# A change to a kernel

A Trainium2 kernel in raw Bass. Each change is traced through the code before it is run; then its result is given, and at the end why.

## The inputs

From the reference program:

~~~python
kernel_name = 'mk_decoder_preln_d1_seqx_r4_526f86'
~~~

The reference program's inputs, by name, type and shape:

~~~text
x: float32 [4, 512, 512]
ctx_2048: float32 [4, 512, 512]
L0_attn_Wq: float32 [512, 512]
L0_attn_Wk: float32 [128, 512]
L0_attn_Wv: float32 [128, 512]
L0_attn_Wo: float32 [512, 512]
L0_ffn_w_gate: float32 [2048, 512]
L0_ffn_w_up: float32 [2048, 512]
L0_ffn_w_down: float32 [512, 2048]
~~~

## The kernel

This version passes the check below. Parts that the changes do not touch are left out, as marked.

~~~python
import numpy as np
import concourse.bass as bass
from concourse import mybir
from contextlib import ExitStack
F32 = mybir.dt.float32
F32R = mybir.dt.float32r
BF16 = mybir.dt.bfloat16
ALU = mybir.AluOpType
ACT = mybir.ActivationFunctionType
AX = mybir.AxisListType
P = 128
BATCH, SEQ, DIM = 4, 512, 512
TOKENS = BATCH * SEQ
TILES = TOKENS // P
TPB = SEQ // P
KD = DIM // P
HEADS, GROUPS, HDIM = 32, 8, 16
GSZ = HEADS // GROUPS
XHEADS, XROWS = 8, 64
FF = 2048
# ... lines 21 to 27 left out
UNROLL = 4
# ... lines 29 to 110 left out
def split_maxima(nc, dve, st, keep, i):
# ... lines 112 to 115 left out
    if due(32 * (j // st.RING)):
        dve.wait_ge(keep["m_in"][j % st.RING], 32 * (j // st.RING))
# ... lines 118 to 121 left out
def load_stacks(sp, st, scr, keep, i):
# ... lines 123 to 130 left out
    for qpart, count in ((0, 3), (1, 2), (2, 1)):
        rows = slice(first * HDIM, (first + count) * HDIM)
        src = scr["qp"][qpart, bass.ds(DIM * b + st.HEADROWS * g, st.HEADROWS), :].rearrange("(r j) c -> r (j c)", r=HDIM)
        sp.dma_start(qs[rows, s, :, :].rearrange("p j c -> p (j c)"),
                     src.unsqueeze(1).broadcast_to([HDIM, count, GSZ * SEQ])).then_inc(keep["stacks_in"][s], 16)
        sp.dma_start(ks[rows, s, :], scr["kp"][0:count, bass.ds(P * b + HDIM * g, HDIM), :]
                     .rearrange("s r c -> r s c")).then_inc(keep["stacks_in"][s], 16)
        first += count
def load_maxima(sp, st, keep, j):
    sp.wait_ge(keep["p1_used"], st.use[j + 1, st.TURN] + 1)
    for part in range(2):
        sp.dma_start(keep["qs"][STACK + part:STACK + part + 1, j % st.RING, :, :].rearrange("p j c -> p (j c)"),
                     keep["mrow"][:, j % st.RING, part, :]).then_inc(keep["m_in"][j % st.RING], 16)
def place_attention(nc, ctx, keep, st):
    at = {}
    def here(name, shape, dt=F32):
        at[name] = -(-nc.sbuf_base // 32) * 32
        keep[name] = ctx.enter_context(nc.sbuf_tensor(f"b_{name}", shape, dt))
    for name in ("wg", "tok"):
        at[name] = keep["at"][name]
# ... lines 151 to 157 left out
    over("parts", [P, DIM // P + 1, 3, SEQ], at["wg"], BF16)
    over("wst", [P, 3, FF], at["wg"] + 15 * KB)
    over("rest", [P, 2, SEQ], at["wg"] + 39 * KB)
    over("vts", [P, SEQ], at["wg"] + 43 * KB)
    W = DIM + 2 * P
    over("wraw", [P, KD, W], at["tok"])
    over("x", [P, TPB, DIM], at["tok"] + 12 * KB)
    over("absjunk", [P, 2, FF], at["tok"] + 20 * KB, BF16)
    over("junk", [P, 2 * st.EARLY_BANKS, SEQ], at["tok"] + 28 * KB, BF16)
    over("xhi", [P, 2, KD, SEQ], at["probs"], F32R)
    over("xlo", [P, 2, KD, SEQ], at["probs"] + 16 * KB, F32R)
    over("xn", [P, TPB, DIM], at["probs"] + 32 * KB)
    over("whi", [P, KD, W], at["junk"], F32R)
    over("wlo", [P, KD, W], at["wst"], F32R)
# ... lines 172 to 176 left out
def attention(nc, io, scr, keep):
    st = Steps()
    with ExitStack() as ctx:
        place_attention(nc, ctx, keep, st)
        projections = project_qkv(nc, ctx, io, scr, keep, st)
        heads = self_attention(nc, ctx, io, scr, keep, st)
# ... lines 183 to 203 left out
def project_qkv(nc, ctx, io, scr, keep, st):
# ... lines 205 to 218 left out
    tr = [t[:].rearrange("p (k c) -> p k c", k=KD) for t in keep["a_tr"]]
    tr_first = tr + [t[:].rearrange("p (k c) -> p k c", k=KD) for t in keep["p1_early"]]
# ... lines 221 to 238 left out
    x_d = io["x"].rearrange("(b t p) c -> b p t c", b=BATCH, p=P)
    ffn_d = [io[n] for n in ("w_gate", "w_up", "w_down")]
# ... lines 241 to 248 left out
    def sync(sp):
        for t in range(TPB):
            sp.dma_start(x[:, t, :], x_d[0, :, t, :]).then_inc(x0_in[t], 16)
        for name, at, n in (("wk", DIM, P), ("wq", 0, DIM), ("wv", DIM + P, P)):
            sp.dma_start(wraw[:, :, at:at + n], io[name].rearrange("(k p) n -> p k n", p=P)).then_inc(w_in[name], 16)
        def load_ffn(b, w):
            if due(3 * b + w - 2):
                sp.wait_ge(abs_done, 3 * b + w - 2)
            sp.dma_start(wst[:, w, :], ffn_d[w][:, bass.ds(FF * b, FF)]).then_inc(wst_in[w], 16)
# ... lines 258 to 260 left out
        def store_parts(b, n):
# ... lines 262 to 265 left out
            dst = scr["kp"][:, bass.ds(P * b, P), :] if t == K_TILE else scr["qp"][:, bass.ds(DIM * b + P * t, P), :]
# ... lines 267 to 270 left out
        for b in range(BATCH):
# ... lines 272 to 290 left out
            elif b == 2:
                sp.wait_ge(w_split, len(TILE_ORDER))
                sp.dma_start(wraw[:, :, 0:DIM], io["wo"].rearrange("(k p) n -> p k n", p=P)).then_inc(wof_in, 16)
# ... lines 294 to 297 left out
    def gpsimd(pool):
# ... lines 299 to 346 left out
        pool.dma_start(scr["qp"][:, bass.ds(DIM * (BATCH - 1) + P * t, P), :].rearrange("s r c -> r s c"),
# ... lines 348 to 497 left out
    def tensor(pe):
# ... lines 499 to 504 left out
        def turn(b, t):
# ... lines 506 to 508 left out
            for k in range(KD):
# ... lines 510 to 516 left out
        def tile(b, idx):
# ... lines 518 to 530 left out
            for k in range(KD):
                for wp, xp in ((whi, xhi), (whi, xlo), (wlo, xhi)):
                    last = nc.tensor.matmul(bank, wp[:, k, columns(t)], xp[:, b % 2, k, :], start=n == 0, stop=n == 3 * KD - 1)
# ... lines 534 to 574 left out
def self_attention(nc, ctx, io, scr, keep, st):
# ... lines 576 to 582 left out
    at = [GSZ * sum(width[:kb]) for kb in range(TPB)]
# ... lines 584 to 588 left out
    p1_full, p1_used, m_in = keep["p1_full"], keep["p1_used"], keep["m_in"]
# ... lines 590 to 601 left out
    def pblock(s, kb):
        return probs[:, s, at[kb]:at[kb] + GSZ * width[kb]].rearrange("p (j w) -> p j w", j=GSZ)
# ... lines 604 to 613 left out
    def gpsimd(pool):
        weights = (("w_gate", keep["wg"]), ("w_up", keep["wu"]), ("w_down", keep["wd"]))
        PARTS = KD * FF // PART
        def load(t):
# ... lines 618 to 621 left out
            pool.dma_start(wst[:, t % st.RAW, :], io[weights[t // PARTS][0]][:, bass.ds(PART * (t % PARTS), PART)]).then_inc(wst_in[t % FETCH], 16)
# ... lines 623 to 687 left out
    def tensor(pe):
# ... lines 689 to 691 left out
        for i in range(st.EARLY_STEPS, LAST):
# ... lines 693 to 700 left out
            def second_scores(n):
# ... lines 702 to 705 left out
                if n == 0:
                    pe.wait_ge(m_in[s], 32 * (j2 // st.RING + 1))
# ... lines 708 to 744 left out
def rest_of_layer(nc, io, scr, keep, out):
    H = XROWS
    RUNS = DIM // H
# ... lines 748 to 751 left out
    PSLOTS, QSLOTS, LSLOTS = 5, 4, 3
    NB = FF // 512
    with ExitStack() as ctx:
        m = Store(nc, ctx, "r", keep["semaphores"])
        tok = keep["tok"]
        SLOT = 4 * KD * DIM
        def placed(name, shape, dt=F32):
            at = -(-nc.sbuf_base // 32) * 32
            return m.sb(name, shape, dt), at
        def over(name, shape, at, dt=F32):
            return nc.alloc_sbuf_tensor_at(f"r_{name}", shape, dt, offset=at)
# ... lines 763 to 765 left out
        probs, probs_at = placed("probs", [P, PSLOTS, KD, DIM])
        k2, k2_at = placed("k2", [P, 2, DIM])
        ql = m.sb("ql", [P, LSLOTS, DIM], F32R)
        mrows = m.sb("mrows", [P, 2, DIM], F32R); unit = m.sb("unit", [P, P], F32R)
        vt = m.sb("vt", [P, UNROLL, KD, H])
        halves = m.sb("halves", [P, 2, DIM]); total = m.sb("total", [P, UNROLL, DIM])
        mx = m.sb("mx", [P, 2, H // 2]); mt = m.sb("mt", [P, 2, H // 2])
        den = m.sb("den", [P, DIM]); few = m.sb("few", [2 * RUNS, 2, H]); inv = m.sb("inv", [2 * RUNS, 2, H])
        rden = m.sb("rden", [P, DIM]); y = m.sb("y", [P, UNROLL, DIM])
        stats = m.sb("stats", [P, 2, 6]); mv = m.sb("mv", [P, 2, 2]); rstd = m.sb("rstd", [P, 2]); shift = m.sb("shift", [P, 2]); veps = m.sb("veps", [P, 2])
        zn = over("zn", [P, 2, DIM], k2_at); zq = m.sb("zq", [P, 2, DIM], BF16); zt = m.sb("zt", [P, 2, KD, P], BF16)
        hi = over("hi", [P, 2, KD, P], probs_at, F32R); lo = over("lo", [P, 2, KD, P], probs_at + SLOT // 2, F32R)
# ... lines 778 to 781 left out
        ht = [over(f"ht{k}", [P, KF, P], at, BF16) for k, at in enumerate((kh_at, kh_at + 2 * KF * P))]
# ... lines 783 to 786 left out
        SBANKS = 4
        p1 = [m.ps(f"p1{k}", [P, DIM]) for k in range(BANKS)]
        p2 = [m.ps(f"p2{k}", [P, DIM]) for k in range(SBANKS)]
        pn = m.ps("pn", [P, DIM])
        tr = [p2[0][:].rearrange("p (k c) -> p k c", k=KD), p2[1][:].rearrange("p (k c) -> p k c", k=KD)]
        pj = [p2[2], pn]
        pg, pu, pf, ptr = p1[0:2], p2[0:3], [pn, p2[3]], p1[2][:].bitcast(BF16).rearrange("p (k c) -> p k c", k=2 * KD)
        x_in, stored = m.sems("x_in"), m.sems("stored")
        C = {n: m.sem("c_" + n) for n in ("turned", "hi", "lo", "projected", "x1", "stat", "aggr", "veps", "rstd", "normed", "xh", "xl")}
        k_in, qh_in, ql_in, m_in, vt_in = m.sems("k_in", 2), m.sems("qh_in"), m.sems("ql_in", LSLOTS), m.sems("m_in", 2), m.sems("vt_in", 2)
        padded = m.sem("padded")
        kh_done, kl_done = m.sem("kh_done"), m.sem("kl_done")
        p1_full, p1_used = m.sem("p1_full"), m.sem("p1_used")
        scores, p2_used, halved, summed, weighted = (m.sem(s) for s in ("scores", "p2_used", "halved", "summed", "weighted"))
        mt_done = m.sem("mt_done")
        first_total, second_total = m.sem("first_total"), m.sem("second_total")
        few_in, inv_done, inv_out, rden_in = (m.sem(s) for s in ("few_in", "inv_done", "inv_out", "rden_in"))
        y_kept, y_done, x2_done = m.sem("y_kept"), m.sem("y_done"), m.sem("x2_done")
        y_out = m.sems("y_out")
        S = {n: m.sem("f_" + n) for n in ("veps", "ix", "stat", "aggr", "rstd", "xscale", "factors", "xr", "xq", "gate", "up", "silu",
                                          "prod", "hpart", "hscale", "fh", "cd", "hr", "hq", "down", "y", "x_turned", "zt", "h_turned", "ht")}
        block = ctx.enter_context(nc.Block())
        C_LAST, D_LAST, E_LAST = TILES + 3, HEADS_X + 12, TILES + 4
        HELD = TILES - 3
        D_FIRST, D_BESIDE = 3, 2
        E_FIRST = 2
        E_BESIDE = {HEADS_X + 4 + k: E_FIRST + k for k in range(D_LAST - HEADS_X - 4)}
        def in_turn(attend_output, early, seam, attend_context, first_tokens, feed, behind=0):
            for c in range(C_LAST - D_BESIDE):
                attend_output(c)
                early(c)
            seam()
            for i in range(D_FIRST + D_BESIDE, D_LAST):
                attend_context(i)
                first_tokens(i)
                if i - behind in E_BESIDE:
                    feed(E_BESIDE[i - behind])
            for i in range(E_FIRST + len(E_BESIDE) - behind, E_LAST):
                feed(i)
        KEYS_AT, KEYS_LOW_AT = {6: 0, 10: 1}, {12: 0}
        STEP = KD
        BLOCKS_AT = {8: (1, 0), 10: (1, 1), 12: (2, 0), 14: (2, 1)}
        TURN_AT = TILES
        def unit_of(j, n):
            return j // 2, n % 2, 2 * (j % 2) + n // 2
        p1_use, p2_use = {}, {}
        for i in range(1, D_LAST):
            for n in range(STEP):
                if 0 <= i - 1 < HEADS_X:
                    p1_use["f", i, n] = len(p1_use)
            for n in range(STEP):
                if 0 <= i - 4 < HEADS_X:
                    p2_use["s", i - 4, n] = len(p2_use)
            if i >= 8 and i % 2 == 0 and (i - 8) // 2 < PAIRS:
                p2_use["sum", (i - 8) // 2] = len(p2_use)
        P1_USES, P2_USES = len(p1_use), p2_use["s", HEADS_X - 1, STEP - 1] + 1
        LATE_SUMS, LAST_SUM_BODY = PAIRS - 2, E_FIRST + 2
        def p1_bank(*key):
            return p1[p1_use[key] % BANKS]
        def p2_bank(*key):
            return p2[SBANKS - 1] if key[0] == "sum" and key[1] >= LATE_SUMS else p2[p2_use[key] % SBANKS]
        def pair_due(i, behind):
            s = i - behind
            return s // 2 if s >= 0 and s % 2 == 0 and s < HEADS_X else None
        @block.sync
        def _(sp):
            def load_context_rows(p):
                sp.dma_start(k2[:, p % 2, :], io["ctx"][P * p:P * (p + 1), :]).then_inc(k_in[p % 2], 16)
            def load_query_rows(p):
                sp.wait_ge(stored[p % UNROLL], 32 * (p // UNROLL + 1))
                if due(STEP * 2 * (p - QSLOTS + 1)):
                    sp.wait_ge(scores, STEP * 2 * (p - QSLOTS + 1))
                sp.dma_start(qh[:, p % QSLOTS, :].bitcast(F32), scr["xh"][P * p:P * (p + 1), :]).then_inc(qh_in[p % UNROLL], 16)
            def load_query_low(p):
                if due(STEP * 2 * (p - LSLOTS + 1)):
                    sp.wait_ge(scores, STEP * 2 * (p - LSLOTS + 1))
                sp.dma_start(ql[:, p % LSLOTS, :].bitcast(F32), scr["xl"][P * p:P * (p + 1), :]).then_inc(ql_in[p % LSLOTS], 16)
            def load_maxima(p):
                sp.wait_ge(mt_done, p + 1)
                if p == 0:
# ... lines 867 to 877 stand in the diff
                        if due(j - UNROLL + 1):
                            sp.wait_ge(C["x1"], j - UNROLL + 1)
                        sp.dma_start(o_in[:, j % UNROLL, :], io["x"][P * j:P * (j + 1), :]).then_inc(x_in[j % UNROLL], 16)
                j = i - 3
                if 0 <= j < TILES:
                    sp.wait_ge(C["xl"], j + 1)
                    for name, tile in (("xh", xh), ("xl", xl)):
                        sp.dma_start(scr[name][P * j:P * (j + 1), :], tile[:, j % UNROLL, :].bitcast(F32)).then_inc(stored[j % UNROLL], 16)
            def early(c):
                if c == 4:
                    load_context_rows(0)
                    load_context_rows(1)
                elif c == 5:
                    load_query_rows(0)
                elif c == 7:
                    load_query_low(0)
                    load_query_rows(1)
                elif c == 10:
                    load_query_low(1)
                    load_query_rows(2)
                elif c == 13:
                    sp.wait_ge(kl_done, 1)
                    load_context_rows(2)
            def attend_context(i):
                p = pair_due(i, 3)
                if p is not None:
                    load_maxima(p)
                p = pair_due(i, -1)
                if p is not None and p >= 3:
                    sp.wait_ge(kl_done, p - 1)
                    load_context_rows(p)
                p = pair_due(i, -2)
                if p is not None and p >= 3:
                    load_query_rows(p)
                p = pair_due(i, 1)
                if p is not None and p >= 2:
                    load_query_low(p)
                p = pair_due(i, 3)
# ... lines 916 to 924 stand in the diff
                    sp.dma_start(scr["inv"][2 * RUNS * p:2 * RUNS * (p + 1), :], inv[:, p % 2, :]).then_inc(inv_out, 16)
                p = pair_due(i, 12)
                if p is not None:
                    sp.wait_ge(inv_out, 16 * (p + 1))
                    if due(p):
                        sp.wait_ge(y_done, p)
                    for a in range(2):
                        at = RUNS * (2 * p + a)
                        sp.dma_start(rden[a * H:(a + 1) * H, :], scr["inv"][at:at + RUNS, :].rearrange("r c -> (r c)")
                                     .unsqueeze(0).broadcast_to([H, DIM])).then_inc(rden_in, 16)
            def feed(i):
                j = i - 4
                if 0 <= j < TILES:
                    sp.wait_ge(S["y"], j + 1)
                    sp.dma_start(out[P * j:P * (j + 1), :], res[:, j % UNROLL, :]).then_inc(y_out[j % UNROLL], 16)
            def first_tokens(i):
                pass
            def seam():
                attend_context(3)
                attend_output(C_LAST - 2)
                attend_output(C_LAST - 1)
                attend_context(4)
            in_turn(attend_output, early, seam, attend_context, first_tokens, feed, behind=1)
            for s in range(UNROLL):
                sp.wait_ge(y_out[s], 16 * (TILES // UNROLL))
        @block.gpsimd
        def _(pool):
            nc.gpsimd.memset(mrows[:].bitcast(F32), 0.0)
            nc.gpsimd.memset(mx[:], 0.0)
            nc.gpsimd.memset(unit[:].bitcast(F32), 0.0).then_inc(padded, 1)
            pool.wait_ge(padded, 1)
            nc.gpsimd.memset(unit[0:1, :].bitcast(F32), -1.0)
            nc.gpsimd.memset(unit[H:H + 1, :].bitcast(F32), -1.0).then_inc(padded, 1)
            pool.wait_ge(padded, 2)
            def deviation(sems, i):
                s = i % 2
                pool.wait_ge(sems["aggr"], i + 1)
                pool.sem_inc(keep["pool_passed"], 1)
                nc.gpsimd.tensor_scalar(veps[:, s:s + 1], mv[:, s, 1:2], LN_EPS, None, ALU.add).then_inc(sems["veps"], 1)
                pool.wait_ge(sems["veps"], i + 1)
                nc.gpsimd.tensor_tensor(rstd[:, s:s + 1], veps[:, s:s + 1], keep["minus_half"][:, 0:1], ALU.pow).then_inc(sems["rstd"], 1)
            def attend_output(i):
                j = i - 1
                if 0 <= j < TILES:
                    s = j % 2
                    c = slice(s, s + 1)
                    pool.wait_ge(C["aggr"], j + 1)
                    pool.sem_inc(keep["pool_passed"], 1)
                    nc.gpsimd.tensor_scalar(veps[:, c], mv[:, s, 1:2], LN_EPS, None, ALU.add).then_inc(C["veps"], 1)
                    pool.wait_ge(C["veps"], 2 * j + 1)
                    if due(j - 1):
                        pool.wait_ge(C["normed"], j - 1)
                    nc.gpsimd.tensor_tensor(rstd[:, c], veps[:, c], keep["minus_half"][:, 0:1], ALU.pow).then_inc(C["veps"], 1)
                    pool.wait_ge(C["veps"], 2 * j + 2)
                    nc.gpsimd.tensor_scalar(shift[:, c], mv[:, s, 0:1], rstd[:, c], -1.0, ALU.mult, ALU.mult).then_inc(C["rstd"], 1)
            def early(c):
                pass
            def attend_context(i):
                j = i - 6
                if 0 <= j < HEADS_X:
                    p, a = j // 2, j % 2
                    if a == 0:
                        pool.wait_ge(p2_used, p2_use["s", 2 * p + 1, STEP - 1] + 1)
                        if due(p):
                            pool.wait_ge(second_total, p)
                    else:
                        pool.wait_ge(first_total, p + 1)
                    slot = 2 * (p % 2) + a
                    nc.gpsimd.tensor_tensor(halves[:], probs[:, slot, 0:2, :], probs[:, slot, 2:4, :], ALU.add).then_inc(halved, 1)
                    if a == 0:
                        pool.wait_ge(halved, j + 1)
                        if due(p - 1):
                            pool.wait_ge(summed, p - 1)
                        nc.gpsimd.tensor_tensor(total[:, slot, :], halves[:, 0, :], halves[:, 1, :], ALU.add).then_inc(first_total, 1)
                p = pair_due(i, 13)
                if p is not None:
                    pool.wait_ge(y_done, p + 1)
                    nc.gpsimd.tensor_tensor(tok[:, p, :], y[:, p % UNROLL, :], tok[:, p, :], ALU.add).then_inc(x2_done, 1)
            def round_tokens(j):
                s = j % 2
# ... lines 1005 to 1034 left out
        def _(act):
# ... lines 1036 to 1065 left out
            def attend_context(i):
# ... lines 1067 to 1089 left out
                if p is not None:
# ... lines 1091 to 1093 left out
                    for a in range(2):
                        act.dma_start(few[a * RUNS:(a + 1) * RUNS, p % 2, :],
                                      den[a * H:a * H + 1, :].rearrange("o (r c) -> o r c", r=RUNS)).then_inc(few_in, 16)
# ... lines 1097 to 1128 left out
                    nc.scalar.activation(silu[:, n % 2, :], pg[g % len(pg)][:], ACT.Silu, scale=cg[:, j % 3:j % 3 + 1]).then_inc(S["silu"], 1)
                def quantised_products(n):
                    j = i - 3
                    if not 0 <= j < TILES:
                        return
                    half = slice(n * FF // 2, (n + 1) * FF // 2)
                    act.wait_ge(S["hr"], 2 * j + n + 1)
                    if due(2 * (j - 2) + n + 1):
                        act.wait_ge(S["h_turned"], 2 * (j - 2) + n + 1)
                    nc.scalar.activation(hq[:, j % 2, half], h[:, j % 2, half], ACT.Copy, bias=-MAGIC).then_inc(S["hq"], 1)
                def keep_turned_products(n):
                    j = i - 3
                    if not 0 <= j < TILES:
                        return
                    act.wait_ge(S["h_turned"], 2 * j + n + 1)
                    if due(j - 1):
                        act.wait_ge(S["down"], j - 1)
                    nc.scalar.activation(ht[j % 2][:, n * KF // 2:(n + 1) * KF // 2, :], ptr[:], ACT.Copy).then_inc(S["ht"], 1)
                gate(0)
                quantised_products(0)
                gate(1)
                quantised_products(1)
                keep_turned_products(0)
                gate(2)
                if i == LAST_SUM_BODY:
                    keep_sums(PAIRS - 1)
                quantised(i - 1)
                keep_turned_products(1)
                gate(3)
                keep_turned_tokens(i - 1)
            def keep_turned_tokens(j):
                if not 0 <= j < TILES:
                    return
                act.wait_ge(S["x_turned"], j + 1)
                if due(NB * (j - 1)):
                    act.wait_ge(S["up"], NB * (j - 1))
                nc.scalar.activation(zt[:, j % 2, :, :], ptr[:, 0:KD, :], ACT.Copy).then_inc(S["zt"], 1)
            def first_tokens(i):
                if i == HEADS_X + 3:
                    quantised(0)
                    keep_turned_tokens(0)
            def seam():
                attend_output(C_LAST - 2)
                attend_context(3)
                attend_context(4)
            in_turn(attend_output, early, seam, attend_context, first_tokens, feed)
        @block.vector
        def _(dve):
            def moments(sems, i, source):
                nc.vector.bn_stats(stats[:, i % 2, :], source).then_inc(sems["stat"], 1)
                dve.wait_ge(sems["stat"], i + 1)
                dve.sem_inc(keep["dve_passed"], 1)
                nc.vector.bn_aggr(mv[:, i % 2, :], stats[:, i % 2, :]).then_inc(sems["aggr"], 1)
            def attend_output(i):
                if i < TILES:
                    dve.wait_ge(C["hi"], i + 1)
                    nc.vector.tensor_tensor(lo[:, i % 2, :, :], tr[i % 2], hi[:, i % 2, :, :].bitcast(F32),
                                            ALU.subtract).then_inc(C["lo"], 1)
                j = i - 3
                if 0 <= j < TILES:
                    dve.wait_ge(C["xh"], j + 1)
                    nc.vector.tensor_tensor(xl[:, j % UNROLL, :], xn[:, j % 2, :], xh[:, j % UNROLL, :].bitcast(F32),
                                            ALU.subtract).then_inc(C["xl"], 1)
                j = i - 1
                if 0 <= j < TILES:
                    dve.wait_ge(C["projected"], j + 1)
                    dve.wait_ge(x_in[j % UNROLL], 16 * (j // UNROLL + 1))
                    nc.vector.tensor_tensor(tok[:, j, :], pj[j % 2][:], o_in[:, j % UNROLL, :], ALU.add).then_inc(C["x1"], 1)
                    dve.wait_ge(C["x1"], j + 1)
                    if due(j - 1):
                        dve.wait_ge(C["rstd"], j - 1)
                    moments(C, j, tok[:, j, :])
            def maximum(i, n):
                if not 0 <= i - 1 < HEADS_X:
                    return
                p, a, blk = unit_of(i - 1, n)
                if p1_use["f", i, n] == 0:
                    dve.wait_ge(padded, 1)
                dve.wait_ge(p1_full, p1_use["f", i, n] + 1)
                nc.vector.reduce_max(mx[:, p % 2, KD * a + blk:KD * a + blk + 1], p1_bank("f", i, n)[:], AX.X).then_inc(p1_used, 1)
# ... lines 1209 to 1215 stand in the diff
                if due(STEP * 2 * (p - 1)):
                    dve.wait_ge(scores, STEP * 2 * (p - 1))
                nc.vector.tensor_tensor(kl[:, p % 2, :], k2[:, p % 2, :], kh[:, p % UNROLL, :].bitcast(F32), ALU.subtract).then_inc(kl_done, 1)
            def early(c):
                for first, (i, b) in BLOCKS_AT.items():
                    if c in (first, first + 1):
                        maximum(i, 2 * b + c - first)
                if c in KEYS_LOW_AT:
                    keys_low(KEYS_LOW_AT[c])
                if c == TURN_AT:
                    turn_maxima(0)
            def attend_context(i):
                maximum(i, 0)
                p = pair_due(i, 8)
                if p is not None:
                    dve.wait_ge(halved, 2 * p + 2)
                    if due(p - 1):
                        dve.wait_ge(summed, p - 1)
                    nc.vector.tensor_tensor(total[:, 2 * (p % 2) + 1, :], halves[:, 0, :], halves[:, 1, :], ALU.add).then_inc(second_total, 1)
                maximum(i, 1)
                p = pair_due(i, 10)
                if p is not None:
                    dve.wait_ge(few_in, 32 * (p + 1))
                    if due(p - 1):
                        dve.wait_ge(inv_out, 16 * (p - 1))
                    nc.vector.reciprocal(inv[:, p % 2, :], few[:, p % 2, :]).then_inc(inv_done, 1)
                maximum(i, 2)
                p = pair_due(i, 2)
                if p is not None and p >= 1:
                    keys_low(p)
                maximum(i, 3)
                if p is not None and p >= 1:
                    turn_maxima(p)
                p = pair_due(i, 13)
                if p is not None:
                    dve.wait_ge(rden_in, 32 * (p + 1))
                    dve.wait_ge(y_kept, p + 1)
                    nc.vector.tensor_tensor(y[:, p % UNROLL, :], y[:, p % UNROLL, :], rden[:], ALU.mult).then_inc(y_done, 1)
            def scale_tokens(j):
                s = j % 2
                c, f = slice(s, s + 1), slice(j % 3, j % 3 + 1)
                dve.wait_ge(S["rstd"], j + 1)
                if due(j - 1):
                    dve.wait_ge(S["xq"], j - 1)
                nc.vector.tensor_scalar(zn[:, s, :], tok[:, j, :], mv[:, s, 0:1], rstd[:, c], ALU.subtract, ALU.mult).then_inc(S["xscale"], 1)
                dve.wait_ge(S["xscale"], 3 * j + 1)
                nc.vector.tensor_reduce(amax[:, c], zn[:, s, :], AX.X, ALU.max, apply_absolute_value=True).then_inc(S["xscale"], 1)
                dve.wait_ge(S["xscale"], 3 * j + 2)
                if due(j - 1):
                    dve.wait_ge(S["xr"], j - 1)
                nc.vector.tensor_scalar(sx[:, c], amax[:, c], 1.0 / 127.0, Q_EPS, ALU.mult, ALU.add).then_inc(S["xscale"], 1)
                dve.wait_ge(S["xscale"], 3 * j + 3)
                nc.vector.reciprocal(ix[:, c], sx[:, c]).then_inc(S["ix"], 1)
                nc.vector.tensor_scalar(cg[:, f], sx[:, c], keep["wscale"][:, 0:1], None, ALU.mult)
                nc.vector.tensor_scalar(cu[:, f], sx[:, c], keep["wscale"][:, 1:2], None, ALU.mult).then_inc(S["factors"], 1)
            def token_moments(j):
                dve.wait_ge(x2_done, j + 1)
                moments(S, j, tok[:, j, :])
            def feed(i):
                def product(n):
                    j = i - 2
                    if not 0 <= j < TILES:
                        return
                    g = NB * j + n
                    dve.wait_ge(S["silu"], g + 1)
                    dve.wait_ge(S["up"], g + 1)
                    if n == 0 and due(2 * (j - 1)):
                        dve.wait_ge(S["hq"], 2 * (j - 1))
                    nc.vector.tensor_tensor(h[:, j % 2, n * 512:(n + 1) * 512], pu[g % len(pu)][:], silu[:, n % 2, :],
                                            ALU.mult).then_inc(S["prod"], 1)
                def chunk_max(n):
                    j = i - 2
                    if not 0 <= j < TILES:
                        return
                    dve.wait_ge(S["prod"], NB * j + n + 1)
                    nc.vector.tensor_reduce(hpart[:, j % 2, n:n + 1], h[:, j % 2, n * 512:(n + 1) * 512], AX.X, ALU.max,
                                            apply_absolute_value=True).then_inc(S["hpart"], 1)
                def result(j):
                    if not 0 <= j < TILES:
                        return
# ... lines 1296 to 1311 left out
                j = i - 2
                if 0 <= j < TILES:
                    s = j % 2
                    c = slice(s, s + 1)
                    dve.wait_ge(S["hpart"], NB * (j + 1))
                    nc.vector.tensor_reduce(hmax[:, c], hpart[:, s, :], AX.X, ALU.max).then_inc(S["hscale"], 1)
                    dve.wait_ge(S["hscale"], 4 * j + 1)
                    nc.vector.tensor_scalar(htrue[:, c], hmax[:, c], cu[:, j % 3:j % 3 + 1], 1.0 / 127.0, ALU.mult, ALU.mult).then_inc(S["hscale"], 1)
                    dve.wait_ge(S["hscale"], 4 * j + 2)
                    nc.vector.tensor_scalar(sh[:, c], htrue[:, c], Q_EPS, None, ALU.add).then_inc(S["hscale"], 1)
                    dve.wait_ge(S["hscale"], 4 * j + 3)
                    nc.vector.reciprocal(ih[:, c], sh[:, c]).then_inc(S["hscale"], 1)
                    dve.wait_ge(S["hscale"], 4 * j + 4)
                    if due(2 * (j - 1)):
                        dve.wait_ge(S["hr"], 2 * (j - 1))
                    nc.vector.tensor_scalar(fh[:, c], cu[:, j % 3:j % 3 + 1], ih[:, c], None, ALU.mult).then_inc(S["fh"], 1)
                    nc.vector.tensor_scalar(cd[:, j % UNROLL:j % UNROLL + 1], sh[:, c], keep["wscale"][:, 2:3], None, ALU.mult).then_inc(S["cd"], 1)
                result(i - 4)
                if i < TILES:
                    scale_tokens(i)
            def first_tokens(i):
                if i == 24:
                    token_moments(0)
                elif i == 27:
                    token_moments(1)
                elif i == HEADS_X + 1:
                    scale_tokens(0)
                elif i == HEADS_X + 2:
                    scale_tokens(1)
            def seam():
                attend_context(3)
                attend_output(C_LAST - 2)
                attend_output(C_LAST - 1)
                attend_context(4)
            in_turn(attend_output, early, seam, attend_context, first_tokens, feed)
        @block.tensor
        def _(pe):
            def attend_output(i):
                if i < TILES:
                    if due(i - 1):
                        pe.wait_ge(C["lo"], i - 1)
                    for k in range(KD):
                        last = nc.tensor.transpose(tr[i % 2][:, k, :], tok[:, i, k * P:(k + 1) * P], keep["ident"][:])
                    last.then_inc(C["turned"], 1)
                j = i - 1
                if 0 <= j < TILES:
                    pe.wait_ge(C["lo"], j + 1)
                    if due(j - 1):
                        pe.wait_ge(C["x1"], j - 1)
                    n = 0
                    for k in range(KD):
                        for xp, wp in ((hi, "wo_hi"), (hi, "wo_lo"), (lo, "wo_hi")):
                            last = nc.tensor.matmul(pj[j % 2][:], xp[:, j % 2, k, :], keep[wp][:, k, :], start=n == 0,
                                                    stop=n == 3 * KD - 1)
                            n += 1
                    last.then_inc(C["projected"], 1)
            def first_scores(i, b):
                if not 0 <= i - 1 < HEADS_X:
                    return
                for a in range(2):
                    n = 2 * b + a
                    p, _, blk = unit_of(i - 1, n)
                    if n == 0:
                        pe.wait_ge(qh_in[p % UNROLL], 16 * (p // UNROLL + 1))
                        pe.wait_ge(kh_done, p + 1)
                    if due(p1_use["f", i, n] - BANKS + 1):
                        pe.wait_ge(p1_used, p1_use["f", i, n] - BANKS + 1)
                    rows = slice(a * H, (a + 1) * H)
                    nc.tensor.matmul(p1_bank("f", i, n)[:], qh[rows, p % QSLOTS, blk * P:(blk + 1) * P], kh[rows, p % UNROLL, :],
                                     start=True, stop=True).then_inc(p1_full, 1)
            def early(c):
                if c in BLOCKS_AT:
                    first_scores(*BLOCKS_AT[c])
            def second_scores(j, b):
                if not 0 <= j < HEADS_X:
                    return
                p, _, blk = unit_of(j, 2 * b)
                if b == 0 and j % 2 == 0:
                    if p == 0:
                        pe.wait_ge(C["lo"], TILES)
# ... lines 1392 to 1404 stand in the diff
                        if term == 3:
                            last.then_inc(scores, 1)
            def weigh(p, nb):
                if nb == 0:
                    if due(p):
# ... lines 1410 to 1416 stand in the diff
                                            start=nb == 0, stop=nb == KD - 1, skip_group_check=True)
                if nb == KD - 1:
                    last.then_inc(weighted, 1)
            def sum_probs(p):
                pe.wait_ge(first_total, p + 1)
                pe.wait_ge(second_total, p + 1)
                if p < LATE_SUMS:
                    pe.wait_ge(p2_used, p2_use["sum", p] - SBANKS + 1)
                elif p == LATE_SUMS:
                    pe.wait_ge(p2_used, P2_USES)
                else:
                    pe.wait_ge(p2_used, p2_use["sum", p - 1] + 1)
                for a in range(2):
                    last = nc.tensor.matmul(p2_bank("sum", p)[a * H:(a + 1) * H, :], keep["ones64"][:], total[:, 2 * (p % 2) + a, :], start=True, stop=True)
                last.then_inc(summed, 1)
            def attend_context(i):
                for b in range(2):
                    first_scores(i, b)
                    second_scores(i - 4, b)
                p = pair_due(i, 8)
                if p is not None and p < LATE_SUMS:
                    sum_probs(p)
                p = pair_due(i, 5)
                if p is not None:
                    weigh(p, 0)
                    weigh(p, 1)
                p = pair_due(i, 6)
                if p is not None:
                    weigh(p, 2)
                    weigh(p, 3)
                if i == 2 * LATE_SUMS + 8:
                    sum_probs(LATE_SUMS)
            def feed(i):
                def gate_up(n):
                    j = i - 2
                    if not 0 <= j < TILES:
                        return
                    g = NB * j + n
                    if n == 0:
                        pe.wait_ge(S["zt"], j + 1)
                        if j == 0:
                            pe.wait_ge(p1_used, P1_USES)
                            pe.wait_ge(p2_used, P2_USES)
                    for bank, w, free, full in ((pg, "wg", "silu", "gate"), (pu, "wu", "prod", "up")):
                        if due(g - len(bank) + 1):
                            pe.wait_ge(S[free], g - len(bank) + 1)
                        for k in range(KD):
                            last = nc.tensor.matmul(bank[g % len(bank)][:], zt[:, j % 2, k, :], keep[w][:, k, n * 512:(n + 1) * 512],
                                                    start=k == 0, stop=k == KD - 1)
                        last.then_inc(S[full], 1)
                def turn_products(j, n):
                    if not 0 <= j < TILES:
                        return
                    pe.wait_ge(S["hq"], 2 * j + n + 1)
                    if n == 0 and j + 1 < TILES:
                        pe.wait_ge(S["zt"], j + 2)
                    else:
                        pe.wait_ge(S["ht"], 2 * j + n)
                    for k in range(2 * KD):
                        at = n * FF // 2 + k * P
                        last = nc.tensor.transpose(ptr[:, k, :], hq[:, j % 2, at:at + P], keep["identb"][:])
                    last.then_inc(S["h_turned"], 1)
                def down(j, first=0, count=KF):
                    if not 0 <= j < TILES:
                        return
                    if first == 0:
                        if j == 0:
                            pe.wait_ge(y_kept, PAIRS)
                        elif j == 1:
                            pe.wait_ge(p2_used, p2_use["sum", PAIRS - 1] + 1)
                        else:
                            pe.wait_ge(S["y"], j - 1)
                    for k in range(first, first + count):
                        if k % (KF // 2) == 0:
                            pe.wait_ge(S["ht"], 2 * j + k // (KF // 2) + 1)
                        last = nc.tensor.matmul(pf[j % 2][:], ht[j % 2][:, k, :], keep["wd"][:, k, :], start=k == 0, stop=k == KF - 1)
                    if first + count == KF:
                        last.then_inc(S["down"], 1)
                j = i - 3
                gate_up(0)
# ... lines 1497 to 1511 left out
            def turn_tokens(j):
# ... lines 1513 to 1521 left out
                for k in range(KD):
# ... lines 1523 to 1531 left out
def decoder(nc, io, out):
    scr = {
        "qp": nc.dram_tensor("q_parts", (3, TOKENS, SEQ), BF16).ap(),
        "kp": nc.dram_tensor("k_parts", (3, BATCH * P, SEQ), BF16).ap(),
        "xh": nc.dram_tensor("x1_normed_high", (TOKENS, DIM), F32).ap(),
        "xl": nc.dram_tensor("x1_normed_low", (TOKENS, DIM), F32).ap(),
        "inv": nc.dram_tensor("inverse_sums", (BATCH * XHEADS * DIM // XROWS, XROWS), F32).ap(),
    }
    with ExitStack() as ctx:
# ... lines 1541 to 1550 left out
        keep["parts_out"], keep["stacks_in"], keep["m_in"] = sems("parts_out", DIM // P + 1), sems("stacks_in", Steps.RING), sems("m_in", Steps.RING)
        for name in ("p1_full", "p1_used", "m_high", "last_out"):
            keep[name] = ctx.enter_context(nc.semaphore(name))
        keep["at"] = {}
        for name, shape, dt in (("wg", [P, KD, FF], BF16), ("wu", [P, KD, FF], BF16), ("wd", [P, KF, DIM], BF16), ("tok", [P, TILES, DIM], F32)):
            keep["at"][name] = -(-nc.sbuf_base // 32) * 32
            keep[name] = sb(name, shape, dt)
        with ExitStack() as early:
            for name in ("wo_hi", "wo_lo"):
                keep[name] = ctx.enter_context(nc.sbuf_tensor(name, [P, KD, DIM], F32R, side="right"))
# ... lines 1561 to 1564 left out
            attention(nc, io, scr, keep)
        rest_of_layer(nc, io, scr, keep, out)
def layouts(inputs):
    a = {k: np.asarray(v) for k, v in inputs.items()}
    ctx = a["ctx_2048"]
    def rows(w, k):
        return np.ascontiguousarray(w.reshape(k, P, -1).transpose(1, 0, 2).reshape(P, -1))
    return {
        "x": np.ascontiguousarray(a["x"].reshape(TOKENS, DIM)),
        "ctx": np.ascontiguousarray(ctx.reshape(TOKENS, DIM)),
        "ctx_t": np.ascontiguousarray(ctx.reshape(BATCH * XHEADS, XROWS, DIM).transpose(0, 2, 1)),
# ... lines 1576 to 1578 left out
        "w_gate": rows(a["L0_ffn_w_gate"].T, KD), "w_up": rows(a["L0_ffn_w_up"].T, KD), "w_down": rows(a["L0_ffn_w_down"].T, KF),
    }
def kernel(**inputs):
# ... lines 1582 to 1585 left out
    io = {k: nc.dram_tensor(f"in_{k}", a.shape, mybir.dt.from_np(a.dtype), kind="ExternalInput").ap() for k, a in arrays.items()}
    out = nc.dram_tensor("out", (TOKENS, DIM), F32, kind="ExternalOutput").ap()
    decoder(nc, io, out)
    got = run_bass_kernel_spmd(nc, [{f"in_{k}": a for k, a in arrays.items()}], core_ids=[0])
    return got.results[0]["out"].reshape(BATCH, SEQ, DIM)
~~~

## The check

Each version is built for the chip and then run in the instruction-level simulator with its race detector on. The run must end, and the outputs must be finite and agree with the reference within bounds. A version can fail by a data race, a semaphore race, a deadlock, NaN or inf, wrong values, a read of memory that it has not written, or a refusal by the build. The simulator fills memory that was never written with NaN and refuses most reads of bytes that still belong to an earlier tile.

## Change 1, to the kernel above

~~~diff
--- before.py
+++ after.py
@@ -867,11 +867,10 @@
                     sp.wait_ge(padded, 2)
                 if due(STEP * 2 * (p - 1)):
                     sp.wait_ge(scores, STEP * 2 * (p - 1))
-                for a in range(2):
-                    row = mrows[a * H:a * H + 1, p % 2, :].bitcast(F32).rearrange("o (k g c) -> o k g c", k=KD, g=KD)
-                    for g in range(KD):
-                        at = g * P // KD + KD * a
-                        sp.dma_start(row[:, :, g, :], mt[at:at + KD, p % 2, :]).then_inc(m_in[p % 2], 16)
+                rows = mrows[0:H + 1:H, p % 2, :].bitcast(F32).rearrange("a (k g c) -> a k g c", k=KD, g=KD)
+                for g in range(KD):
+                    at = g * P // KD
+                    sp.dma_start(rows[:, :, g, :], mt[at:at + 2 * KD, p % 2, :]).then_inc(m_in[p % 2], 16)
             def attend_output(i):
                 for j in range(2) if i == 0 else (i + 1,):
                     if j < TILES:
@@ -916,9 +915,8 @@
                 if p is not None:
                     if due(p - 1):
                         sp.wait_ge(weighted, p - 1)
-                    for a in range(2):
-                        sp.dma_start(vt[:, 2 * (p % 2) + a, :, :], io["ctx_t"][bass.ds(2 * p + a, 1)].rearrange("o (k p) c -> p (o k) c", p=P)
-                                     ).then_inc(vt_in[p % 2], 16)
+                    sp.dma_start(vt[:, 2 * (p % 2):2 * (p % 2) + 2, :, :], io["ctx_t"][bass.ds(2 * p, 2)].rearrange("o (k p) c -> p o k c", p=P)
+                                 ).then_inc(vt_in[p % 2], 16)
                 p = pair_due(i, 11)
                 if p is not None:
                     sp.wait_ge(inv_done, p + 1)
@@ -1209,7 +1207,7 @@
             def turn_maxima(p):
                 dve.wait_ge(p1_used, STEP * 2 * (p + 1))
                 if p >= 2:
-                    dve.wait_ge(m_in[p % 2], 128 * (p // 2))
+                    dve.wait_ge(m_in[p % 2], 64 * (p // 2))
                 nc.vector.transpose(mt[:, p % 2, :], mx[:, p % 2, :]).then_inc(mt_done, 1)
             def keys_low(p):
                 dve.wait_ge(kh_done, p + 1)
@@ -1392,13 +1390,14 @@
                         pe.wait_ge(C["x1"], TILES - 1)
                     pe.wait_ge(kl_done, p + 1)
                     pe.wait_ge(ql_in[p % LSLOTS], 16 * (p // LSLOTS + 1))
-                    pe.wait_ge(m_in[p % 2], 128 * (p // 2 + 1))
                 for term, (left, right) in enumerate(((kh[:, p % UNROLL, :], qh[:, p % QSLOTS, :]), (kl[:, p % 2, :], qh[:, p % QSLOTS, :]),
                                                       (kh[:, p % UNROLL, :], ql[:, p % LSLOTS, :]), (unit, mrows[:, p % 2, :]))):
                     for a in range(2):
                         use = p2_use["s", j, 2 * b + a]
                         if term == 0 and due(use - SBANKS + 1):
                             pe.wait_ge(p2_used, use - SBANKS + 1)
+                        if term == 3 and a == 0 and b == 0 and j % 2 == 0:
+                            pe.wait_ge(m_in[p % 2], 64 * (p // 2 + 1))
                         rows = slice(a * H, (a + 1) * H)
                         weights = unit[rows, :] if term == 3 else left[rows, blk * P:(blk + 1) * P]
                         last = nc.tensor.matmul(p2_bank("s", j, 2 * b + a)[:], weights, right[rows, :], start=term == 0, stop=term == 3)
@@ -1410,7 +1409,7 @@
                         pe.wait_ge(y_kept, p)
                     else:
                         pe.wait_ge(C["x1"], TILES)
-                    pe.wait_ge(vt_in[p % 2], 32 * (p // 2 + 1))
+                    pe.wait_ge(vt_in[p % 2], 16 * (p // 2 + 1))
                 pe.wait_ge(p2_used, p2_use["s", 2 * p + nb // 2, 2 * (nb % 2) + 1] + 1)
                 for a in range(2):
                     last = nc.tensor.matmul(pn[a * H:(a + 1) * H, :], vt[:, 2 * (p % 2) + a, nb, :], probs[:, 2 * (p % 2) + a, nb, :],
~~~

### Trace

1. The diff, hunk by hunk.
- `load_maxima` (sync): eight DMAs per pair (two `a`, four `g`) become four. Each goes from `mt[at:at + 2*KD, p % 2, :]` to `mrows[0:H + 1:H, ...]` and increments `m_in[p % 2]`.
- `attend_context` (sync): two `vt` loads become one over two slots, incrementing `vt_in[p % 2]`.
- `turn_maxima` (vector): wait 128*(p//2) becomes 64*(p//2).
- `second_scores` (tensor): the `m_in` wait moves from the head into term 3, and its constant becomes 64.
- `weigh` (tensor): the `vt_in` wait becomes 16*(p//2+1).

2. Does the merged maxima copy move the same bytes? `maximum` writes `mx[:, p % 2, KD*a + blk]`, so columns 0-3 are a=0 and 4-7 are a=1. The Trainium skill's VectorE page says the DVE transpose works in 32x32 blocks, so `mt` partition 32g + KD*a + blk, column c holds the maximum of partition 32g + c.
- Before: for a=1, g=2, source partitions 68-71 went to `mrows` partition 64, at k*128 + 64 + c.
- After: for g=2, at = 64 and the source is partitions 64-71, shape [8, 32]. The destination is [2, 4, 32]: a steps 64 partitions, k steps 128 elements, c steps 1. In flat order source row 4a + k meets (a, k), so rows 68-71 reach partition 64 at k*128 + 64 + c, as before.
- g=0 takes partitions 0-7 and g=3 takes 96-103, with the last destination columns 480-511. All 512 columns of both rows are written.

3. Is the stepped slice right and legal? 0:65:64 names partitions 0 and 64, inside 128. The rule about one row per step on dim 0 is for compute engine operands, and this is a DMA. The DMA warning concerns a non-leading dim that steps partitions; here the 64-partition step is dim 0, and k and c stay inside the row at 128 and 1. The source steps partitions only in dim 0 too. On a partition step above one in dim 0 of a DMA the Trainium skill does not say anything direct.

4. Would the builder refuse [8, 32] against [2, 4, 32]? `load_stacks` passes `qs[rows, s, :, :]` as [16*count, 2048] against a source broadcast to [16, count, 2048]; for count 3 that is [48, 2048] against [16, 3, 2048]. The `ks` copy does likewise with [48, 512] and [16, 3, 512]. So that builder accepts one dim facing its factored form, in element order. The factored side here is SBUF rather than DRAM, which leaves a small uncertainty and no visible fault. Both sides are F32 after `bitcast(F32)`, so no cast arises on the sync queue.

5. `m_in` counts. Four DMAs of 16 give 64 per pair on its parity. For p=0 the PE waits `m_in[0]` >= 64; for p=1, `m_in[1]` >= 64; for p=2, `m_in[0]` >= 128; for p=15, `m_in[1]` >= 64*8 = 512, the total of pairs 1, 3, ..., 15. On the vector side p=2 waits for 64 (pair 0 read out of `mt` slot 0) and p=15 waits for 64*7 = 448 (pairs 1 to 13). Every wait is the full sum of what has been issued up to that point.

6. Can a later pair's increments fill an earlier wait? The DMA page warns of two DMAs in flight on one semaphore. Pair 2 shares `m_in[0]` with pair 0, but `sp.wait_ge(scores, STEP * 2 * (p - 1))` gives 8 at p=2, and score 8 is the stop matmul of pair 0's last block, behind the PE's wait for 64. Four DMAs of one pair do share the semaphore, but the wait asks for their whole total. This is ordered.

7. The moved wait: which accesses does it no longer cover? Terms 0 to 2 now run before `m_in`. They read `kh` and `qh` (waited in `first_scores` by `qh_in` and `kh_done`, earlier in the PE stream), `kl` (`kl_done`, p + 1) and `ql` (`ql_in`). None of these came through `m_in`. Term 3 reads `unit` and `mrows`; the wait precedes its first matmul at j even, b=0, a=0, and the later ones (a=1, b=1, j odd) follow in the PE's order. The `unit` memsets reach it through `sp.wait_ge(padded, 2)` before pair 0's DMAs.

8. Do the PSUM writes that now start earlier meet older readers? At p=0 uses 0 to 3 take p2[0..3] with no `p2_used` wait. p2[0] and p2[1] were `tr`, read by `hi` and `lo`; `C["lo"] >= TILES` covers both since each `lo` follows its `hi`. p2[2] was `pj[0]`, last written for tile 14 and read by the x1 add; `C["x1"] >= 15` covers it. p2[3] is outside `tr` and `pj`. For p=1, j=2, use 8 waits `p2_used` >= 5, still at term 0. Accumulation groups are one per bank (a alternates banks), `start` on term 0, so the delay inside a group clears nothing.

9. Can the new place deadlock? For pair p the PE reaches term 3 in body 2p+4. The maxima need first scores of bodies 2p+1 and 2p+2, the transpose is in vector body 2p+2 and the DMAs in sync body 2p+3, which wait for scores of pair p-2. None depends on pair p's terms 0 to 2, so the later wait only relaxes the old order. For p=0 the transpose is in `early` at c=16.

10. Is the `vt` load the same data? Destination `vt[:, 2*(p%2):2*(p%2)+2, :, :]` is [128, 2, 4, 64]; source `ctx_t[2p:2p+2]` is [2, 512, 64] turned to p o k c, [128, 2, 4, 64]. Element (q, o, k, c) is row 128k + q of head 2p + o, as before. p=15: heads 30-31, slots 2-3, in range of 32 and 4. In `ctx_t`, o steps 32768 = 4*8192 and k steps 8192; in `vt`, o steps 256 = 4*64. So o and k fold into one dim of 8, and the pattern has no more dims than the old one.

11. `vt_in` counts. One DMA gives 16 per pair. `weigh` waits for 16 at p=0 and 1, 32 at p=2, 128 at p=15. Overwrite of pair p-2's slots waits `weighted` >= p-1: 1 at p=2, after the matmuls of pair 0. The same chain keeps pair 2's increments behind the PE's first wait.

12. Other users of `m_in` or `vt_in` in the layer's tail could stand in lines left out of the scalar block; the printed code shows only the four waits changed. The name `rows` in `load_maxima` is local.

13. Weighing. No printed access loses its ordering, and totals, regions and element order agree. The riskiest new access is the DMA into partitions 0 and 64 of `mrows`, closed for addressing by the partition step being dim 0, and for ordering by the term 3 `pe.wait_ge(m_in[p % 2], 64 * (p // 2 + 1))`. The residual risk is a builder refusal of that shape pair or step. The forecast is a pass.

Verdict before the run: it passes the check (chance of passing: 87 in 100).

### Result

The version passed the check. It also gave the right result on a Trainium2 chip.

## Why change 1 passed

A near version was refused by the build:

~~~text
AssertionError: Cannot rearrange SBTensorHandle or PSumTensorHandle across different partitions
  line 818, in in_turn: seam()
  line 941, in seam: attend_context(3)
  line 902, in attend_context: load_maxima(p)
  line 872, in load_maxima: mt[:, p % 2, :].rearrange("(g r) c -> r g c", g=KD)[KD * a:KD * (a + 1)]).then_inc(m_in[p % 2], 16)
~~~

From that version to this one (the hunks that bear on the fault; 2 others are left out):

~~~diff
--- before.py
+++ after.py
@@ -868,7 +868,8 @@
                 if due(STEP * 2 * (p - 1)):
                     sp.wait_ge(scores, STEP * 2 * (p - 1))
-                for a in range(2):
-                    sp.dma_start(mrows[a * H:a * H + 1, p % 2, :].bitcast(F32).rearrange("o (k g c) -> o k g c", k=KD, g=KD),
-                                 mt[:, p % 2, :].rearrange("(g r) c -> r g c", g=KD)[KD * a:KD * (a + 1)]).then_inc(m_in[p % 2], 16)
+                rows = mrows[0:H + 1:H, p % 2, :].bitcast(F32).rearrange("a (k g c) -> a k g c", k=KD, g=KD)
+                for g in range(KD):
+                    at = g * P // KD
+                    sp.dma_start(rows[:, :, g, :], mt[at:at + 2 * KD, p % 2, :]).then_inc(m_in[p % 2], 16)
             def attend_output(i):
                 for j in range(2) if i == 0 else (i + 1,):
@@ -1208,5 +1208,5 @@
                 dve.wait_ge(p1_used, STEP * 2 * (p + 1))
                 if p >= 2:
-                    dve.wait_ge(m_in[p % 2], 32 * (p // 2))
+                    dve.wait_ge(m_in[p % 2], 64 * (p // 2))
                 nc.vector.transpose(mt[:, p % 2, :], mx[:, p % 2, :]).then_inc(mt_done, 1)
             def keys_low(p):
@@ -1391,5 +1391,4 @@
                     pe.wait_ge(kl_done, p + 1)
                     pe.wait_ge(ql_in[p % LSLOTS], 16 * (p // LSLOTS + 1))
-                    pe.wait_ge(m_in[p % 2], 32 * (p // 2 + 1))
                 for term, (left, right) in enumerate(((kh[:, p % UNROLL, :], qh[:, p % QSLOTS, :]), (kl[:, p % 2, :], qh[:, p % QSLOTS, :]),
                                                       (kh[:, p % UNROLL, :], ql[:, p % LSLOTS, :]), (unit, mrows[:, p % 2, :]))):
@@ -1398,4 +1397,6 @@
                         if term == 0 and due(use - SBANKS + 1):
                             pe.wait_ge(p2_used, use - SBANKS + 1)
+                        if term == 3 and a == 0 and b == 0 and j % 2 == 0:
+                            pe.wait_ge(m_in[p % 2], 64 * (p // 2 + 1))
                         rows = slice(a * H, (a + 1) * H)
                         weights = unit[rows, :] if term == 3 else left[rows, blk * P:(blk + 1) * P]
~~~

The version most easily breaks in the move of block maxima out of `mt`. Their partitions are 32g + 4a + k, so one copy per head would have to step partitions in two dims. The near version asked for that: `mt[:, p % 2, :].rearrange("(g r) c -> r g c", g=KD)[KD * a:KD * (a + 1)]`. The build stopped there: "Cannot rearrange SBTensorHandle or PSumTensorHandle across different partitions". That rule comes from the message. The DMA page's warning on non-leading dims that step partitions agrees.

This version loops over `g` and takes a plain slice, `mt[at:at + 2 * KD, p % 2, :]`: eight adjacent partitions, a = 0 then a = 1. On the other side, `mrows[0:H + 1:H, ...]` steps 64 partitions in dim 0. Its rearrange, `"a (k g c) -> a k g c"`, splits only the free dim. Source row 4a + k meets (a, k).

Four copies of 16 give 64 per pair, which both `m_in` waits expect. The moved `pe.wait_ge(m_in[p % 2], 64 * (p // 2 + 1))` precedes the first read of `mrows` in term 3. The merged `vt` copy gives 16, matched in `weigh`. The near version's 32 fitted its own two copies, so the counts were not its fault.

The trace in hindsight. The forecast was right. Step 2 decided the addressing, with steps 3 and 4 on legality and steps 5 and 7 on counts and the moved wait. One count is false: step 12 says that four waits changed, but the diff changes three, two on `m_in` (one of them also moved) and one on `vt_in`, as step 1 lists them. Nothing in the forecast rests on that count. Recounted: rows 68-71 reach partition 64, `m_in` ends at 512, the vector wait for pair 15 is 448, and use 8 waits for 5.

The result settles the doubts left open in steps 3 and 4: this builder accepts the 64-partition step in dim 0 of a DMA and the pair [8, 32] against [2, 4, 32], and the chip gave the right result. Step 4 argued by likeness to `load_stacks`, and step 12 rested on left-out lines. The trace named no second fault.

To carry over. When SBUF DMAs are merged to cut their number, check that each on-chip side keeps its partitions in one dim, by plain or stepped slice and not by a rearrange that splits them. Then recount every wait on the semaphore, including a wait that has moved, against the first read it guards.
